# Semaphore waits and weight-split lookahead at the sweep and loop boundaries of the fused long-convolution and LoRA-MLP kernel (adapter selection on GpSimd, Scalar and Vector sweep loops)

A Trainium2 kernel in raw Bass, reviewed for correctness before it was run.

## The reference

~~~python
import numpy as np
import jax
import jax.numpy as jnp
def _softmax(x, axis=-1):
    return jax.nn.softmax(x, axis=axis)
def _gelu(x):
    return jax.nn.gelu(x, approximate=True)
def _silu(x):
    return jax.nn.silu(x)
def _sigmoid(x):
    return jax.nn.sigmoid(x)
def _layernorm(x, axis=-1, eps=1e-05):
    m = jnp.mean(x, axis=axis, keepdims=True)
    v = jnp.var(x, axis=axis, keepdims=True)
    return (x - m) / jnp.sqrt(v + eps)
def _scatter_add(tgt, idx, src, axis=0):
    return tgt.at[idx].add(src)
def _segment_sum(src, seg, n):
    return jax.ops.segment_sum(src, seg, n)
kernel_name = 'mk_cond_resid_d2_seqx_r4_2b70ec'
def setup_inputs(seed: int=0):
    np.random.seed(seed)
    _w = jnp.asarray
    def _rec_inputs():
        import jax
        import jax.numpy as jnp
        _rk = jax.random.key(seed)
        x = -0.0003929 + 0.9999 * jax.random.normal(jax.random.fold_in(_rk, 1), (32, 64, 1024), jnp.float32)
        _lenS = 64 - jax.random.randint(jax.random.fold_in(_rk, 7), (32,), 0, max(1, 64 // 4) + 1, jnp.int32)
        _lenS2 = 64 - jax.random.randint(jax.random.fold_in(_rk, 8), (32,), 0, max(1, 64 // 4) + 1, jnp.int32)
        itok_B_8_3872 = jax.random.randint(jax.random.fold_in(_rk, 11), (32,), 8, 3873, jnp.int32)
        itok_B_2_6 = jax.random.randint(jax.random.fold_in(_rk, 12), (32,), 2, 7, jnp.int32)
        return (x, itok_B_8_3872, itok_B_2_6)
    x, itok_B_8_3872, itok_B_2_6 = _rec_inputs()
    def _L0_cond_setup():
        import math
        import jax, jax.numpy as jnp
        import numpy as np
        H, N, B, L = (64, 64, 16, 1024)
        DT_MIN, DT_MAX = (0.001, 0.1)
        def _get_kernel(log_dt, C, log_A_real, A_imag, length):
            Cc = C[..., 0] + 1j * C[..., 1]
            dt = jnp.exp(log_dt)
            A = -jnp.exp(log_A_real) + 1j * A_imag
            dtA = A * dt[:, None]
            P = dtA[:, :, None] * jnp.arange(length, dtype=jnp.float32)
            Cs = Cc * (jnp.exp(dtA) - 1.0) / A
            K = 2.0 * jnp.einsum('hn,hnl->hl', Cs, jnp.exp(P)).real
            return K
        key = jax.random.key(seed)
        ks = jax.random.split(key, 6)
        u = jax.random.normal(ks[0], (B, H, L), dtype=jnp.float32)
        length = jax.random.randint(ks[1], (B,), 0, L)
        log_dt = jax.random.uniform(ks[2], (H,), dtype=jnp.float32) * (math.log(DT_MAX) - math.log(DT_MIN)) + math.log(DT_MIN)
        C = jax.random.normal(ks[3], (H, N, 2), dtype=jnp.float32)
        log_A_real = jnp.log(0.5 * jnp.ones((H, N), dtype=jnp.float32))
        A_imag = math.pi * jnp.broadcast_to(jnp.arange(N, dtype=jnp.float32), (H, N))
        D = jax.random.normal(ks[4], (H,), dtype=jnp.float32)
        return {'u': u, 'length': length, 'log_dt': log_dt, 'C': C, 'log_A_real': log_A_real, 'A_imag': A_imag, 'D': D}
    _L0_cond_all = _L0_cond_setup()
    _L0_cond_in = {k: v for k, v in _L0_cond_all.items() if k in ('log_dt', 'C', 'log_A_real', 'A_imag', 'D')}
    del _L0_cond_all
    def _L1_cond_setup():
        import jax, jax.numpy as jnp
        import numpy as np
        B, N, H, F = (4, 128, 1024, 2752)
        L, R, RANK = (1, 16, 16)
        SCALE = 0.5
        key = jax.random.key(seed)
        ks = jax.random.split(key, 12)
        nrm = lambda k, shape, fan: jax.random.normal(k, shape, jnp.float32) * fan ** (-0.5)
        inp = {'x': jax.random.normal(ks[0], (B, N, H), jnp.float32), 'W_gate': nrm(ks[1], (F, H), H), 'W_up': nrm(ks[2], (F, H), H), 'W_down': nrm(ks[3], (H, F), F), 'A_gate': nrm(ks[4], (L, R, RANK, H), H), 'B_gate': nrm(ks[5], (L, R, F, RANK), RANK), 'A_up': nrm(ks[6], (L, R, RANK, H), H), 'B_up': nrm(ks[7], (L, R, F, RANK), RANK), 'A_down': nrm(ks[8], (L, R, RANK, F), F), 'B_down': nrm(ks[9], (L, R, H, RANK), RANK), 'lora_indices': jax.random.randint(ks[10], (B,), 0, R), 'layer_idx': 0}
        return inp
    _L1_cond_all = _L1_cond_setup()
    _L1_cond_in = {k: v for k, v in _L1_cond_all.items() if k in ('W_gate', 'W_up', 'W_down', 'A_gate', 'B_gate', 'A_up', 'B_up', 'A_down', 'B_down')}
    del _L1_cond_all
    return {'x': x, 'itok_B_8_3872': itok_B_8_3872, 'itok_B_2_6': itok_B_2_6, 'L0_cond_log_dt': _L0_cond_in['log_dt'], 'L0_cond_C': _L0_cond_in['C'], 'L0_cond_log_A_real': _L0_cond_in['log_A_real'], 'L0_cond_A_imag': _L0_cond_in['A_imag'], 'L0_cond_D': _L0_cond_in['D'], 'L1_cond_W_gate': _L1_cond_in['W_gate'], 'L1_cond_W_up': _L1_cond_in['W_up'], 'L1_cond_W_down': _L1_cond_in['W_down'], 'L1_cond_A_gate': _L1_cond_in['A_gate'], 'L1_cond_B_gate': _L1_cond_in['B_gate'], 'L1_cond_A_up': _L1_cond_in['A_up'], 'L1_cond_B_up': _L1_cond_in['B_up'], 'L1_cond_A_down': _L1_cond_in['A_down'], 'L1_cond_B_down': _L1_cond_in['B_down']}
def reference(x, itok_B_8_3872, itok_B_2_6, L0_cond_log_dt, L0_cond_C, L0_cond_log_A_real, L0_cond_A_imag, L0_cond_D, L1_cond_W_gate, L1_cond_W_up, L1_cond_W_down, L1_cond_A_gate, L1_cond_B_gate, L1_cond_A_up, L1_cond_B_up, L1_cond_A_down, L1_cond_B_down):
    import jax
    import jax.numpy as jnp
    def _L0_cond_ref(u, length, log_dt, C, log_A_real, A_imag, D):
        import math
        import jax, jax.numpy as jnp
        import numpy as np
        H, N, B, L = (64, 64, 16, 1024)
        DT_MIN, DT_MAX = (0.001, 0.1)
        def _get_kernel(log_dt, C, log_A_real, A_imag, length):
            Cc = C[..., 0] + 1j * C[..., 1]
            dt = jnp.exp(log_dt)
            A = -jnp.exp(log_A_real) + 1j * A_imag
            dtA = A * dt[:, None]
            P = dtA[:, :, None] * jnp.arange(length, dtype=jnp.float32)
            Cs = Cc * (jnp.exp(dtA) - 1.0) / A
            K = 2.0 * jnp.einsum('hn,hnl->hl', Cs, jnp.exp(P)).real
            return K
        Bq, Hq, Lq = u.shape
        mask = (jnp.arange(Lq) < length[:, None]).astype(u.dtype)
        u_m = u * mask[:, None, :]
        kernel = _get_kernel(log_dt, C, log_A_real, A_imag, Lq)
        n = 2 * Lq
        k_f = jnp.fft.rfft(kernel, n=n)
        u_f = jnp.fft.rfft(u_m, n=n)
        y = jnp.fft.irfft(u_f * k_f, n=n)[..., :Lq]
        y = y + u_m * D[:, None]
        return y * mask[:, None, :]
    def _L1_cond_ref(x, W_gate, W_up, W_down, A_gate, B_gate, A_up, B_up, A_down, B_down, lora_indices, layer_idx):
        import jax, jax.numpy as jnp
        import numpy as np
        B, N, H, F = (4, 128, 1024, 2752)
        L, R, RANK = (1, 16, 16)
        SCALE = 0.5
        def lora_add(base, inp, A, B):
            Ab = A[layer_idx][lora_indices]
            Bb = B[layer_idx][lora_indices]
            t = jnp.einsum('bri,bni->bnr', Ab, inp)
            return base + jnp.einsum('bor,bnr->bno', Bb, t) * SCALE
        gate = lora_add(jnp.einsum('bnh,fh->bnf', x, W_gate), x, A_gate, B_gate)
        up = lora_add(jnp.einsum('bnh,fh->bnf', x, W_up), x, A_up, B_up)
        act = jax.nn.silu(gate) * up
        down = lora_add(jnp.einsum('bnf,hf->bnh', act, W_down), act, A_down, B_down)
        return down
    x = x + _L0_cond_ref(x, itok_B_8_3872, L0_cond_log_dt, L0_cond_C, L0_cond_log_A_real, L0_cond_A_imag, L0_cond_D)
    x = x + _L1_cond_ref(x, L1_cond_W_gate, L1_cond_W_up, L1_cond_W_down, L1_cond_A_gate, L1_cond_B_gate, L1_cond_A_up, L1_cond_B_up, L1_cond_A_down, L1_cond_B_down, itok_B_2_6, 0)
    return x
_drawn_inputs = setup_inputs
def setup_inputs(seed=0):
    import zlib
    import numpy as np
    out = dict(_drawn_inputs(seed))
    spreads = {'L0_cond_log_A_real': (-0.6931471824645996, 0.2)}
    factors = {}
    for name, (base, spread) in spreads.items():
        noise = np.random.default_rng([zlib.crc32(name.encode()), seed]).standard_normal(out[name].shape)
        drawn = base * np.exp(spread * noise) if base else spread * noise
        out[name] = jnp.asarray(drawn.astype(out[name].dtype))
    for name, factor in factors.items():
        out[name] = (out[name] * factor).astype(out[name].dtype)
    return out
~~~

## The kernel before

This version passed the check below.

Parts that the change does not touch are left out, as marked.

~~~python
from contextlib import ExitStack
import numpy as np
import concourse.bass as bass
from concourse import mybir
F32 = mybir.dt.float32
F32R = mybir.dt.float32r
I32 = mybir.dt.int32
ALU = mybir.AluOpType
ACT = mybir.ActivationFunctionType
P = 128
B, H, L = 32, 64, 1024
F = 2752
R, RANK = 16, 16
C = L // P
G = 8
BG = B // G
SW = 4
T = B * H // SW
HB = H * BG
FT = F // P
FR = F - FT * P
KT = FT + 1
NS = 64
NA = 32
KPAD = P + L
HG = 8
NG = H // HG
NTT = 4
NCV = 4
GU0 = 3
TD0 = GU0 + 2 * FT
DN0 = TD0 + 3
UNITS = DN0 + 3 * C
NSLOT = 3
UW = 10
assert UNITS % NSLOT == 0 and GU0 % NSLOT == 0 and (2 * FT) % 6 == 0
GUT = C + 1
TDT = (8, 8, 6)
DNT = (8, 8, 7)
EV_TG, EV_TU, EV_L, EV_GU, EV_TD, EV_Y = 0, 1, 2, 3, 3 + FT, 5 + FT
EVS = EV_Y + C
HIS = 4 + FT
SIL = 2 + FT
GATHERS = 17
ACS = 1 + FT
CA, CB, CPOS, CMASK, CPH, CAL, CBE, CNAL = 0, 32, 64, 72, 80, 81, 82, 83
NC_ = 84
MAGIC = 12582912.0
TWO_PI = 6.283185307179586
PI_A = 6.28125
PI_B = 1014 / 2 ** 19
PI_C = TWO_PI - PI_A - PI_B
LN_A = 0.693359375
LN_B = 0.6931471805599453 - LN_A
SIN_SCALE = float(np.nextafter(np.float32(TWO_PI), np.float32(0)))
def build(nc, xt_d, xn_d, idx_d, len_d, par_d, cst_d, wgu_d, wl_d, bgu_d, wd_d, wdl_d, bd_d,
          ag_d, au_d, ad_d, out_d):
    k_d = nc.dram_tensor("k_pad", [H, KPAD], F32, kind="Internal")
    x1_d = nc.dram_tensor("x1_keep", [P, G, C, HB], F32, kind="Internal").ap()
    bgs_d = nc.dram_tensor("bgu_sel", [SW, FT + 1, P, 2 * P], F32, kind="Internal").ap()
    bds_d = nc.dram_tensor("bd_sel", [SW, C, P, 2, P], F32, kind="Internal").ap()
    ags_d = nc.dram_tensor("a_gate_sel", [SW, P, C * P], F32, kind="Internal").ap()
    aus_d = nc.dram_tensor("a_up_sel", [SW, P, C * P], F32, kind="Internal").ap()
    ads_d = nc.dram_tensor("a_down_sel", [SW, P, KT * P], F32, kind="Internal").ap()
    k_ap = k_d.ap()
    with ExitStack() as ctx:
        START = (nc.sbuf_base + 31) // 32 * 32
        ARENA = 206 * 1024
        ctx.enter_context(nc.sbuf_tensor("arena", [P, ARENA], mybir.dt.uint8))
# ... lines 70 to 77 left out
        common = Region(START)
        raw = common.take("raw", [NSLOT, UW * P])
        whi = common.take("whi", [NSLOT, UW * P], F32R)
        wlo = common.take("wlo", [NSLOT, UW * P], F32R)
        cst = common.take("cst", [NC_])
        idx = common.take("idx", [2 * B], I32)
# ... lines 84 to 93 left out
        zero = a.take("zero", [P])
        sm = {n: a.take("sm_" + n, [2 * H if n in ("z", "ek", "er", "ep", "es") else H]) for n in (
            "z", "ek", "er", "ep", "es", "dre", "dim", "r", "rc", "v", "kk", "cs", "sn", "ed", "er1", "ei",
            "nr", "ni", "u1", "u2", "u3", "u4", "ar", "den", "c1", "c2")}
# ... lines 98 to 118 left out
        ps = [ctx.enter_context(nc.psum_tensor(f"ps{i}", [P, 512], F32)) for i in range(8)]
        def sem(name):
            return ctx.enter_context(nc.semaphore(name))
# ... lines 122 to 141 left out
        s_bg = sem("s_bg")
        s_al = sem("s_al")
        s_acp = sem("s_acp")
        s_ast = sem("s_ast")
        s_raw = [sem(f"s_raw{i}") for i in range(NSLOT)]
        s_whi = sem("s_whi")
        s_wlo = sem("s_wlo")
        s_unit = sem("s_unit")
        s_ev = sem("s_ev")
        s_hi = sem("s_hi")
        s_sil = sem("s_sil")
# ... lines 153 to 157 left out
        s_xres = [sem(f"s_xres{i}") for i in range(2)]
        s_out = [sem(f"s_out{i}") for i in range(2)]
        block = ctx.enter_context(nc.Block())
        @block.sync
        def _(sp):
# ... lines 163 to 183 left out
            with sp.Fori(1, NG) as g:
                sp.wait_ge(s_kst, 16 * (g + 1))
                for i in range(HG):
                    sp.wait_ge(s_conv, HG * g + i - NTT + 1)
                    toeplitz(HG * g + i, i % NTT)
                    if i % NTT == 0:
                        sp.wait_ge(s_x1, HG * g + i - NTT)
                        residual(2 * g + i // NTT, i // NTT)
            def load(j, m, first, second, n0):
                slot = m % NSLOT
                if n0 is not None:
                    sp.wait_ge(s_wlo, n0 - NSLOT + 1)
                for dst, src in (first, second):
                    sp.dma_start(raw[:, slot, dst[0] * P:dst[1] * P], src).then_inc(s_raw[slot], 16)
            def head_units(j, n0):
                sp.wait_ge(s_bg, 16 * GATHERS * (j + 1))
                for m, src in ((0, ags_d), (1, aus_d)):
                    load(j, m, ((0, 4), src[j, :, 0:4 * P]), ((4, 8), src[j, :, 4 * P:8 * P]),
                         None if n0 is None else n0 + m)
                load(j, 2, ((0, 8), wl_d), ((8, 10), bgs_d[j, FT]), None if n0 is None else n0 + 2)
            def body_units(j):
                n0 = UNITS * j
                with sp.Fori(0, FT // 3) as t:
                    for q in range(6):
                        half = q % 2
                        load(j, GU0 + q,
                             ((0, 8), wgu_d[3 * t + q // 2, :, half * C * P:(half + 1) * C * P]),
                             ((8, 9), bgs_d[j, 3 * t + q // 2, :, half * P:(half + 1) * P]),
                             n0 + GU0 + 6 * t + q)
                k0 = 0
                for u, k in enumerate(TDT):
                    load(j, TD0 + u, ((0, 4), ads_d[j, :, k0 * P:(k0 + 4) * P]),
                         ((4, k), ads_d[j, :, (k0 + 4) * P:(k0 + k) * P]), n0 + TD0 + u)
                    k0 += k
                with sp.Fori(0, C) as c:
                    for u in range(3):
                        n = n0 + DN0 + 3 * c + u
                        if u < 2:
                            load(j, DN0 + u, ((0, 4), wd_d[c, :, u * 8 * P:(u * 8 + 4) * P]),
                                 ((4, 8), wd_d[c, :, (u * 8 + 4) * P:(u + 1) * 8 * P]), n)
                        else:
                            load(j, DN0 + u, ((0, 5), wd_d[c, :, 16 * P:21 * P]),
                                 ((5, 7), bds_d[j, c].rearrange("p g n -> p (g n)")), n)
            sp.wait_ge(s_ast, 16 * 3 * SW)
            head_units(0, None)
            with sp.Fori(0, SW - 1) as j:
                body_units(j)
                head_units(j + 1, UNITS * (j + 1))
            body_units(SW - 1)
        @block.gpsimd
        def _(pool):
            pool.memset(zero[:, :], 0.0).then_inc(s_zero, 1)
            pool.wait_ge(s_idx, 16)
            pool.wait_ge(s_xt, 16 * 4)
            def gather_b(j):
                pool.dma_start(bds_d[j, :, 0:FR, :, :], wdl_d).then_inc(s_bg, 16)
                for b8 in range(8):
                    r = pool.value_load(idx[0:1, bass.ds(8 * j + b8, 1)], min_val=0, max_val=R - 1)
                    pool.dma_start(bgs_d[j, :, b8 * RANK:(b8 + 1) * RANK, :], bgu_d[r]).then_inc(s_bg, 16)
                    p0 = FR + (b8 % BG) * RANK
                    pool.dma_start(bds_d[j, :, p0:p0 + RANK, b8 // BG, :], bd_d[r]).then_inc(s_bg, 16)
            gather_b(0)
            for m, (src, dst, kt) in enumerate(((ag_d, ags_d, C), (au_d, aus_d, C), (ad_d, ads_d, KT))):
                if m:
                    pool.wait_ge(s_ast, 16 * SW * m)
                pool.dma_start(a_all[:, 0:kt, :], src).then_inc(s_al, 16)
                pool.wait_ge(s_al, 16 * (m + 1))
                with pool.Fori(0, SW) as j:
                    pool.wait_ge(s_ast, 16 * (SW * m + j))
                    sel = a_sel[:, 0:kt * P].rearrange("p (k n) -> p k n", n=P)
                    for b8 in range(8):
                        r = pool.value_load(idx[0:1, bass.ds(8 * j + b8, 1)], min_val=0, max_val=R - 1)
                        pool.tensor_copy(sel[:, :, b8 * RANK:(b8 + 1) * RANK],
                                         a_all[:, 0:kt, bass.ds(r * RANK, RANK)]).then_inc(s_acp, 1)
                    pool.wait_ge(s_acp, 8 * (SW * m + j + 1))
                    pool.wait_ge(s_al, 16 * (m + 1))
                    pool.dma_start(dst[j], a_sel[:, 0:kt * P]).then_inc(s_ast, 16)
            pool.wait_ge(s_ast, 16 * 3 * SW)
            pool.wait_ge(s_x1, H)
            for j in range(SW):
                pool.dma_start(x1_d[:, 2 * j:2 * j + 2],
                               xt[:, 2 * j:2 * j + 2].rearrange("p g c h b -> p g c (h b)")).then_inc(s_x1st, 16)
            with pool.Fori(1, SW) as j:
                pool.wait_ge(s_bg, 16 * GATHERS * j)
                pool.wait_ge(s_x1st, 16 * SW)
                gather_b(j)
        @block.tensor
        def _(pe):
            def k_group(g):
                pe.wait_ge(s_tab, g + 1)
                for i in range(HG):
                    last = nc.tensor.matmul(ps[7][0:NA, i * NA:(i + 1) * NA], tb["gg"][:, i, :], tb["e2"][:, i, :],
                                            start=True, stop=True)
                last.then_inc(s_kmm, 1)
            def conv(h, slot, wait, first=False):
                pe.wait_ge(s_tt[slot], wait)
                if not first:
                    pe.wait_ge(s_cev, h - NCV + 1)
                for d in range(C):
                    mov = xt[:, :, 0:C - d, h, :].rearrange("p g c b -> p c g b")
                    last = nc.tensor.matmul(ps[slot][:, d * B:C * B], tt[:, slot, d * P:(d + 1) * P], mov,
                                            start=(d == 0), stop=(d == C - 1), skip_group_check=True)
                last.then_inc(s_conv, 1)
            k_group(0)
            k_group(1)
            pe.wait_ge(s_xt, 16 * 4)
            for h in range(NTT):
                conv(h, h, 16, first=True)
            for h in range(NTT, HG):
                conv(h, h % NTT, 32)
            k_group(2)
            with pe.Fori(1, NG - 2) as g:
                for i in range(HG):
                    conv(HG * g + i, i % NTT, 16 * (2 * g + i // NTT + 1))
                k_group(g + 2)
            for g in (NG - 2, NG - 1):
                for i in range(HG):
                    conv(HG * g + i, i % NTT, 16 * (2 * g + i // NTT + 1))
            def passes(out, slot, k, hi, lo, start, stop, rows=P):
                w_hi = whi[0:rows, slot, k * P:(k + 1) * P]
                w_lo = wlo[0:rows, slot, k * P:(k + 1) * P]
                nc.tensor.matmul(out, w_hi, hi, start=start, stop=False, skip_group_check=True)
                nc.tensor.matmul(out, w_hi, lo, start=False, stop=False, skip_group_check=True)
                return nc.tensor.matmul(out, w_lo, hi, start=False, stop=stop, skip_group_check=True)
            def x_tiles(bank, slot, stop):
                for k in range(C):
                    last = passes(ps[bank][:, :], slot, k, xhi[:, k, :], xlo[:, k, :], k == 0, stop and k == C - 1)
                return last
            def sweep(j):
                n0 = UNITS * j
                for m in range(2):
                    pe.wait_ge(s_wlo, n0 + m + 1)
                    for k in range(C):
                        if m == 0:
                            pe.wait_ge(s_xlo, C * j + k + 1)
                        last = passes(ps[m][:, :], m, k, xhi[:, k, :], xlo[:, k, :], k == 0, k == C - 1)
                    last.then_inc(s_unit, 1)
                pe.wait_ge(s_wlo, n0 + 3)
                x_tiles(2, 2, False)
                pe.wait_ge(s_t, 3 * j + 2)
                passes(ps[2][:, :], 2, 8, tghi[:, 0, :], tglo[:, 0, :], False, False)
                passes(ps[2][:, :], 2, 9, tghi[:, 1, :], tglo[:, 1, :], False, True).then_inc(s_unit, 1)
                with pe.Fori(0, FT // 3) as t:
                    for q in range(6):
                        bank, slot = (GU0 + q) % 6, q % NSLOT
                        pe.wait_ge(s_wlo, n0 + GU0 + 6 * t + q + 1)
                        if q % 2 == 0:
                            pe.wait_ge(s_ev, EVS * j + 3 * t + q // 2 + 1)
                        x_tiles(bank, slot, False)
                        passes(ps[bank][:, :], slot, C, tghi[:, q % 2, :], tglo[:, q % 2, :],
                               False, True).then_inc(s_unit, 1)
                k0 = 0
                for u, kt in enumerate(TDT):
                    pe.wait_ge(s_wlo, n0 + TD0 + u + 1)
                    pe.wait_ge(s_act, ACS * j + min(k0 + kt + 1, ACS))
                    for k in range(kt):
                        kk, rows = k0 + k, P if k0 + k < FT else FR
                        last = passes(ps[6][:, :], u, k, acthi[0:rows, kk, :], actlo[0:rows, kk, :],
                                      kk == 0, kk == FT, rows)
                    last.then_inc(s_unit, 1)
                    k0 += kt
                def output(c, bank):
                    for u, kt in enumerate(DNT):
                        pe.wait_ge(s_wlo, n0 + DN0 + 3 * c + u + 1)
                        if u == 0:
                            pe.wait_ge(s_ev, EVS * j + EV_Y + c - 1)
                        for k in range(min(kt, FT - 8 * u)):
                            last = passes(ps[bank][:, :], u, k, acthi[:, 8 * u + k, :], actlo[:, 8 * u + k, :],
                                          u + k == 0, False)
                        if u == 2:
                            pe.wait_ge(s_t, 3 * j + 3)
                            for g in range(2):
                                cols = slice(g * HB, (g + 1) * HB)
                                last = passes(ps[bank][:, cols], u, 5 + g, acthi[:, FT, cols], actlo[:, FT, cols],
                                              False, True)
                        last.then_inc(s_unit, 1)
                with pe.Fori(0, C // 2) as c2:
                    output(2 * c2, 7)
                    output(2 * c2 + 1, 6)
            with pe.Fori(0, SW) as j:
                sweep(j)
        @block.scalar
        def _(act):
            act.wait_ge(s_small, 1)
            nc.scalar.activation(sm["sn"][:, :], sm["r"][:, :], ACT.Sin, scale=SIN_SCALE).then_inc(s_smallA, 1)
            nc.scalar.activation(sm["cs"][:, :], sm["rc"][:, :], ACT.Sin, scale=SIN_SCALE).then_inc(s_smallA, 1)
            def tables(g):
                act.wait_ge(s_arg, g + 1)
                nc.scalar.activation(tb["m1"][:], tb["q1"][:], ACT.Exp).then_inc(s_trig, 1)
                nc.scalar.activation(tb["m2"][:], tb["q2"][:], ACT.Exp).then_inc(s_trig, 1)
                nc.scalar.activation(tb["s1"][:], tb["f"][:], ACT.Sin, scale=SIN_SCALE).then_inc(s_trig, 1)
                nc.scalar.activation(tb["co1"][:], tb["fc"][:], ACT.Sin, scale=SIN_SCALE).then_inc(s_trig, 1)
                nc.scalar.activation(tb["s2"][:], tb["f3"][:], ACT.Sin, scale=SIN_SCALE).then_inc(s_trig, 1)
                act.wait_ge(s_ksb, g + 1)
                dst = k_ap[bass.ds(HG * g, HG), P:KPAD].rearrange("h (a b) -> a h b", b=NA)
                act.dma_start(dst, ksb[0:NA, :, :]).then_inc(s_kst, 16)
                act.wait_ge(s_kst, 16 * (g + 1))
            with act.Fori(0, NG) as g:
                tables(g)
            def split_hi(unit, m, cols, first=False):
                loads, n = unit
                slot = m % NSLOT
                act.wait_ge(s_raw[slot], loads)
                if not first:
                    act.wait_ge(s_unit, n - NSLOT + 1)
                nc.scalar.activation(whi[:, slot, 0:cols * P], raw[:, slot, 0:cols * P], ACT.Copy).then_inc(s_whi, 1)
            def unit(j, m, t=0):
                return (UNITS // NSLOT * 32 * j + 32 * (m // NSLOT + 1) + 64 * t, UNITS * j + m + 6 * t)
            def t_hi(j, e):
                act.wait_ge(s_ev, EVS * j + e + 1)
                nc.scalar.activation(tghi[:, e, :], atmp[:, e, :], ACT.Copy).then_inc(s_hi, 1)
            def act_hi(j, ev, k, slot, rows=P):
                act.wait_ge(s_ev, ev + 1)
                nc.scalar.activation(acthi[0:rows, bass.ds(k, 1), :].rearrange("p a n -> p (a n)"),
                                     atmp[0:rows, slot, :], ACT.Copy).then_inc(s_hi, 1)
            def x_hi(c, src):
                nc.scalar.activation(xhi[:, c, :], src, ACT.Copy).then_inc(s_xhi, 1)
            def x1_chunk(j, c):
                return x1_d[:, bass.ds(2 * j, 2), c, :]
            def by_group(tile):
                return tile.rearrange("p (g n) -> p g n", g=2)
            def residual_in(j, c):
                act.wait_ge(s_ev, EVS * j + (EV_Y + c - 1 if c >= 2 else 0))
                act.dma_start(by_group(xres[:, c % 2, :]), x1_chunk(j, c)).then_inc(s_xres[c % 2], 16)
            def next_x_in(j, c):
                act.wait_ge(s_xlo, C * (j + 1) + max(c - 1, 0))
                act.dma_start(by_group(xstage[:, c % 2, :]), x1_chunk(j + 1, c)).then_inc(s_xst[c % 2], 16)
            def store(j, c):
                act.wait_ge(s_ev, EVS * j + EV_Y + c + 1)
                act.dma_start(out_d[:, bass.ds(2 * j, 2), c, :],
                              by_group(ostage[:, c % 2, :])).then_inc(s_out[c % 2], 16)
            def steps_gu(j, t, look):
                for q in range(6):
                    m = GU0 + 1 + q
                    look(m + 2, t)
                    act.wait_ge(s_unit, UNITS * j + m + 6 * t)
                    i3, bank = q // 2, (GU0 + q) % 6
                    if q % 2 == 0:
                        nc.scalar.activation(sg[:, i3, :], ps[bank][:, :], ACT.Silu).then_inc(s_sil, 1)
                    else:
                        act_hi(j, EVS * j + EV_GU + 3 * t + i3, 3 * t + i3, i3)
            def sweep(j, last):
                def look(m, t=0):
                    if m < UNITS:
                        cols = (GUT if m < TD0 else TDT[m - TD0] if m < DN0 else DNT[(m - DN0) % 3])
                        cols = UW if m == 2 else C if m < 2 else cols
                        split_hi(unit(j, m, t), m, cols)
                    elif not last:
                        split_hi(unit(j + 1, m - UNITS), m, C)
                look(2)
                act.wait_ge(s_unit, UNITS * j + 1)
                look(3)
                t_hi(j, 0)
                look(4)
                t_hi(j, 1)
                look(5)
                act.wait_ge(s_unit, UNITS * j + 3)
                nc.scalar.activation(sg[0:FR, 2, :], ps[2][0:FR, :], ACT.Silu).then_inc(s_sil, 1)
                nc.scalar.activation(upc[0:FR, :], ps[2][FR:P, :], ACT.Copy).then_inc(s_sil, 1)
                act.wait_ge(s_x1st, 16 * SW)
                act_hi(j, EVS * j + EV_L, FT, 2, FR)
                with act.Fori(0, FT // 3 - 1) as t:
                    steps_gu(j, t, look)
                steps_gu(j, FT // 3 - 1, lambda m, t: look(m + 6 * t))
                for m in (46, 47, 48):
                    look(m + 2)
                act.wait_ge(s_ev, EVS * j + EV_TD + 2)
                nc.scalar.activation(acthi[FR:P, FT, :], atmp[FR:P, 0, :], ACT.Copy).then_inc(s_hi, 1)
                for c in range(2):
                    residual_in(j, c)
                    if not last:
                        next_x_in(j, c)
                for c in range(C):
                    look(DN0 + 3 * c + 3)
                    if c:
                        store(j, c - 1)
                    if c and c + 1 < C:
                        residual_in(j, c + 1)
                        if not last:
                            next_x_in(j, c + 1)
                    if not last:
                        act.wait_ge(s_xst[c % 2], 16 * (C // 2) * j + 16 * (c // 2 + 1))
                        x_hi(c, xstage[:, c % 2, :])
                    for m in range(DN0 + 3 * c + 4, min(DN0 + 3 * c + 6, UNITS + 2)):
                        look(m)
                store(j, C - 1)
            act.wait_ge(s_x1, H)
            act.wait_ge(s_ast, 16 * 3 * SW)
            for c in range(C):
                x_hi(c, xt[:, 0:2, c, :, :].rearrange("p g h b -> p g (h b)"))
                if c < 2:
                    split_hi(unit(0, c), c, C, first=True)
            with act.Fori(0, SW - 1) as j:
                sweep(j, False)
            sweep(SW - 1, True)
            for i in range(2):
                act.wait_ge(s_out[i], 16 * SW * C // 2)
        @block.vector
        def _(dve):
            V = nc.vector
            count = [0]
            def link(ins):
                count[0] += 1
                ins.then_inc(s_chain, 1)
                dve.wait_ge(s_chain, count[0])
            dve.wait_ge(s_in, 16 * 3)
            def exp(dst, z, n):
                k, r, p, s = (sm[x][:, 0:n] for x in ("ek", "er", "ep", "es"))
                link(V.tensor_scalar(p, z, 88.0, -87.0, ALU.min, ALU.max))
                link(V.tensor_scalar(k, p, 1.4426950408889634, MAGIC, ALU.mult, ALU.add))
                link(V.tensor_scalar(k, k, MAGIC, None, ALU.subtract))
                link(V.scalar_tensor_tensor(r, k, -LN_A, p, ALU.mult, ALU.add))
                link(V.scalar_tensor_tensor(r, k, -LN_B, r, ALU.mult, ALU.add))
                link(V.tensor_scalar(p, r, 1.0 / 5040, 1.0 / 720, ALU.mult, ALU.add))
                for f in (120, 24, 6, 2, 1):
                    link(V.tensor_tensor(p, p, r, ALU.mult))
                    link(V.tensor_scalar(p, p, 1.0 / f, None, ALU.add))
                link(V.tensor_tensor(p, p, r, ALU.mult))
                link(V.tensor_scalar(p, p, 1.0, None, ALU.add))
                link(V.tensor_scalar(s, k, 127.0, None, ALU.add))
                link(V.tensor_copy(eki[:, 0:n], s))
                link(V.tensor_scalar(eki[:, 0:n], eki[:, 0:n], 23, None, ALU.logical_shift_left))
                link(V.tensor_tensor(dst, p, eki[:, 0:n].bitcast(F32), ALU.mult))
            dt, are = sm["z"][:, 0:H], sm["z"][:, H:2 * H]
            exp(sm["z"][:, :], par[:, 0:2, :].rearrange("p a h -> p (a h)"), 2 * H)
            link(V.tensor_scalar(sm["ar"][:], are, -1.0, None, ALU.mult))
            link(V.tensor_tensor(sm["dre"][:], sm["ar"][:], dt, ALU.mult))
            link(V.tensor_tensor(sm["dim"][:], par[:, 2, :], dt, ALU.mult))
            kk, v, r, rc = (sm[x][:] for x in ("kk", "v", "r", "rc"))
            link(V.tensor_scalar(kk, sm["dim"][:], 1.0 / TWO_PI, MAGIC, ALU.mult, ALU.add))
            link(V.tensor_scalar(kk, kk, MAGIC, None, ALU.subtract))
            link(V.scalar_tensor_tensor(v, kk, -PI_A, sm["dim"][:], ALU.mult, ALU.add))
            link(V.scalar_tensor_tensor(v, kk, -PI_B, v, ALU.mult, ALU.add))
            link(V.scalar_tensor_tensor(v, kk, -PI_C, v, ALU.mult, ALU.add))
            link(V.tensor_scalar(v, v, 1.0 / TWO_PI, None, ALU.mult))
            link(V.tensor_scalar(kk, v, MAGIC, MAGIC, ALU.add, ALU.subtract))
# ... lines 520 to 558 left out
            STEPS = 18
# ... lines 560 to 605 left out
            k_out(0, False)
            tables(1, True)
            k_out(1, True)
            dve.wait_ge(s_xt, 16 * 4)
            with dve.Fori(0, NG - 2) as g:
                for i in range(NTT):
                    evacuate(HG * g + i, i, 0, 16 * (g + 1))
                tables(g + 2, True)
                for i in range(NTT, HG):
                    evacuate(HG * g + i, i % NTT, 1, 16 * (g + 1))
                k_out(g + 2, True)
            with dve.Fori(NG - 2, NG) as g:
                for i in range(HG):
                    evacuate(HG * g + i, i % NTT, i // NTT, 16 * (g + 1))
            def split_lo(n, m, cols):
                slot = m % NSLOT
                dve.wait_ge(s_whi, n + 1)
                V.tensor_tensor(wlo[:, slot, 0:cols * P], raw[:, slot, 0:cols * P],
                                whi[:, slot, 0:cols * P].bitcast(F32), ALU.subtract).then_inc(s_wlo, 1)
            def x_lo(n, c, src):
                dve.wait_ge(s_xhi, n)
                V.tensor_tensor(xlo[:, c, :], src, xhi[:, c, :].bitcast(F32), ALU.subtract).then_inc(s_xlo, 1)
            lmask = cst[:, CMASK:CMASK + 8].rearrange("p (g b) -> p g b", g=2)
            def evac_t(j, m):
                dve.wait_ge(s_unit, UNITS * j + m + 1)
                for g in range(2):
                    cols = slice(g * HB, (g + 1) * HB)
                    ins = V.tensor_tensor(atmp[:, m, cols].rearrange("p (h b) -> p h b", b=BG),
                                          ps[m][:, cols].rearrange("p (h b) -> p h b", b=BG),
                                          lmask[:, g:g + 1, :].broadcast_to([P, H, BG]), ALU.mult)
                ins.then_inc(s_ev, 1)
                dve.wait_ge(s_hi, HIS * j + m + 1)
                V.tensor_tensor(tglo[:, m, :], atmp[:, m, :], tghi[:, m, :].bitcast(F32),
                                ALU.subtract).then_inc(s_t, 1)
            def act_lo(hi_count, k, slot, rows=P):
                dve.wait_ge(s_hi, hi_count)
                one = bass.ds(k, 1)
                V.tensor_tensor(actlo[0:rows, one, :].rearrange("p a n -> p (a n)"), atmp[0:rows, slot, :],
                                acthi[0:rows, one, :].rearrange("p a n -> p (a n)").bitcast(F32),
                                ALU.subtract).then_inc(s_act, 1)
            def steps_gu(j, t, look):
                for q in range(6):
                    m = GU0 + 1 + q
                    look(m + 2, t)
                    if q % 2:
                        i3, bank = q // 2, (GU0 + q) % 6
                        dve.wait_ge(s_unit, UNITS * j + m + 6 * t)
                        dve.wait_ge(s_sil, SIL * j + 2 + 3 * t + i3 + 1)
                        V.tensor_tensor(atmp[:, i3, :], sg[:, i3, :], ps[bank][:, :], ALU.mult).then_inc(s_ev, 1)
                        act_lo(HIS * j + 3 + 3 * t + i3 + 1, 3 * t + i3, i3)
            def sweep(j, last):
                def look(m, t=0):
                    if m < UNITS:
                        cols = (GUT if m < TD0 else TDT[m - TD0] if m < DN0 else DNT[(m - DN0) % 3])
                        cols = UW if m == 2 else C if m < 2 else cols
                        split_lo(UNITS * j + m + 6 * t, m, cols)
                    elif not last:
                        split_lo(UNITS * j + m, m, C)
                look(2)
                look(3)
                evac_t(j, 0)
                look(4)
                evac_t(j, 1)
                look(5)
                dve.wait_ge(s_sil, SIL * j + 2)
                V.tensor_tensor(atmp[0:FR, 2, :], sg[0:FR, 2, :], upc[0:FR, :], ALU.mult).then_inc(s_ev, 1)
                act_lo(HIS * j + 3, FT, 2, FR)
                with dve.Fori(0, FT // 3 - 1) as t:
                    steps_gu(j, t, look)
                steps_gu(j, FT // 3 - 1, lambda m, t: look(m + 6 * t))
                for m in (46, 47, 48):
                    look(m + 2)
                dve.wait_ge(s_unit, UNITS * j + DN0)
                for g in range(2):
                    rows, cols = slice(g * FR, (g + 1) * FR), slice(g * HB, (g + 1) * HB)
                    V.tensor_tensor(atmp[FR:P, 0, cols].rearrange("p (h b) -> p h b", b=BG),
                                    ps[6][rows, cols].rearrange("p (h b) -> p h b", b=BG),
                                    lmask[rows, g:g + 1, :].broadcast_to([FR, H, BG]), ALU.mult).then_inc(s_ev, 1)
                dve.wait_ge(s_hi, HIS * j + HIS)
                V.tensor_tensor(actlo[FR:P, FT, :], atmp[FR:P, 0, :], acthi[FR:P, FT, :].bitcast(F32),
                                ALU.subtract).then_inc(s_t, 1)
                for c in range(C):
                    if not last:
                        x_lo(C * (j + 1) + c + 1, c, xstage[:, c % 2, :])
                    for m in range(DN0 + 3 * c + 1, DN0 + 3 * c + 4):
                        if m + 2 < UNITS + 2:
                            look(m + 2)
                    dve.wait_ge(s_unit, UNITS * j + DN0 + 3 * c + 3)
                    dve.wait_ge(s_xres[c % 2], 16 * (C // 2) * j + 16 * (c // 2 + 1))
                    dve.wait_ge(s_out[c % 2], 16 * (C // 2) * j + 16 * (c // 2))
                    V.tensor_tensor(ostage[:, c % 2, :], ps[7 - c % 2][:, :], xres[:, c % 2, :],
                                    ALU.add).then_inc(s_ev, 1)
            dve.wait_ge(s_x1, H)
            for c in range(C):
                x_lo(c + 1, c, xt[:, 0:2, c, :, :].rearrange("p g h b -> p g (h b)"))
                if c < 2:
                    split_lo(c, c, C)
            with dve.Fori(0, SW - 1) as j:
                sweep(j, False)
            sweep(SW - 1, True)
def constants():
    p = np.arange(P)
    cst = np.zeros((P, NC_), np.float32)
    cst[:, CA:CA + NA] = NA * np.arange(NA)
    cst[:, CB:CB + NA] = np.arange(NA)
    cst[:, CPOS:CPOS + C] = P * np.arange(C)[None, :] + p[:, None]
    cst[:, CMASK:CMASK + 8] = 0.5 * (p[:, None] // RANK == np.arange(8)[None, :])
    cst[:, CPH] = np.where(p < NS, 0.25, 0.0)
    cst[:, CAL] = np.where(p < NS, 2.0, 0.0)
    cst[:, CBE] = np.where(p < NS, 0.0, -2.0)
    cst[:, CNAL] = -cst[:, CAL]
    return cst
def layouts(x, itok_B_8_3872, itok_B_2_6, L0_cond_log_dt, L0_cond_C, L0_cond_log_A_real, L0_cond_A_imag,
            L0_cond_D, L1_cond_W_gate, L1_cond_W_up, L1_cond_W_down, L1_cond_A_gate, L1_cond_B_gate,
            L1_cond_A_up, L1_cond_B_up, L1_cond_A_down, L1_cond_B_down):
    c = np.ascontiguousarray
    a = {}
    xs = np.asarray(x).reshape(G, BG, H, C, P).transpose(4, 0, 3, 2, 1)
    a["xt"] = c(xs[::-1])
    a["xn"] = c(xs.transpose(3, 0, 2, 1, 4).reshape(H // NTT, NTT, P, C * B).transpose(0, 2, 1, 3))
    a["idx"] = c(np.asarray(itok_B_2_6).reshape(1, B))
    a["len"] = c(np.asarray(itok_B_8_3872).reshape(1, B))
    rows = lambda v: np.broadcast_to(np.asarray(v)[None, :], (P, H))
    twice = lambda m: np.concatenate([np.asarray(m).T, np.asarray(m).T], 0)
    Cc = np.asarray(L0_cond_C)
    a["par"] = c(np.stack([rows(L0_cond_log_dt), twice(L0_cond_log_A_real), twice(L0_cond_A_imag),
                           twice(Cc[..., 0]), twice(Cc[..., 1]), rows(L0_cond_D)], 1))
    a["cst"] = constants()
    FW = FT * P
    tiles = lambda w: np.asarray(w)[:FW].reshape(FT, P, C, P).transpose(0, 3, 2, 1).reshape(FT, P, C * P)
    wg, wu = np.asarray(L1_cond_W_gate), np.asarray(L1_cond_W_up)
    a["wgu"] = c(np.concatenate([tiles(wg), tiles(wu)], 2))
    rest = lambda w: w[FW:].reshape(FR, C, P).transpose(2, 1, 0)
    a["wl"] = c(np.concatenate([rest(wg), rest(wu)], 2).reshape(P, C * P))
    bg, bu = (np.asarray(v)[0].transpose(0, 2, 1) for v in (L1_cond_B_gate, L1_cond_B_up))
    bgu = np.zeros((R, FT + 1, RANK, 2 * P), np.float32)
    for n, v in enumerate((bg, bu)):
        bgu[:, :FT, :, n * P:(n + 1) * P] = v[:, :, :FW].reshape(R, RANK, FT, P).transpose(0, 2, 1, 3)
    bgu[:, FT, :, 0:FR] = bg[:, :, FW:]
    bgu[:, FT, :, P + FR:2 * P] = bu[:, :, FW:]
    a["bgu"] = bgu
# ... lines 747 to 760 left out
ORDER = ("xt", "xn", "idx", "len", "par", "cst", "wgu", "wl", "bgu", "wd", "wdl", "bd", "ag", "au", "ad")
def program(arrays):
    import concourse.bacc as bacc
    nc = bacc.Bacc("TRN2", target_bir_lowering=False, num_devices=1)
    args = [nc.dram_tensor(n, arrays[n].shape, mybir.dt.from_np(arrays[n].dtype), kind="ExternalInput").ap()
            for n in ORDER]
    out = nc.dram_tensor("out", (P, G, C, HB), F32, kind="ExternalOutput").ap()
# ... lines 768 to 777 left out
~~~

## The change

The kernel streams 72 weight units per sweep through three slots, splits each into a high and a low float32r part, and multiplies them on TensorE over four sweeps. The change removes the waits whose target is zero on the first trip and states each dependency at the end of the trip that creates it. The split of head unit 2 moves from the start of a sweep to the tail of the one before, and to the prologue for the first sweep, so all three head units are handled alike. The adapter-selection loop and the output staging now drain their own DMAs before the next trip begins.

~~~diff
--- before.py
+++ after.py
@@ -248,17 +248,18 @@
                     pool.wait_ge(s_ast, 16 * SW * m)
                 pool.dma_start(a_all[:, 0:kt, :], src).then_inc(s_al, 16)
                 pool.wait_ge(s_al, 16 * (m + 1))
                 with pool.Fori(0, SW) as j:
-                    pool.wait_ge(s_ast, 16 * (SW * m + j))
                     sel = a_sel[:, 0:kt * P].rearrange("p (k n) -> p k n", n=P)
                     for b8 in range(8):
                         r = pool.value_load(idx[0:1, bass.ds(8 * j + b8, 1)], min_val=0, max_val=R - 1)
                         pool.tensor_copy(sel[:, :, b8 * RANK:(b8 + 1) * RANK],
                                          a_all[:, 0:kt, bass.ds(r * RANK, RANK)]).then_inc(s_acp, 1)
                     pool.wait_ge(s_acp, 8 * (SW * m + j + 1))
                     pool.wait_ge(s_al, 16 * (m + 1))
                     pool.dma_start(dst[j], a_sel[:, 0:kt * P]).then_inc(s_ast, 16)
+                    pool.wait_ge(s_ast, 16 * (SW * m + j + 1))
+                    pool.wait_ge(s_al, 16 * (m + 1))
             pool.wait_ge(s_ast, 16 * 3 * SW)
             pool.wait_ge(s_x1, H)
             for j in range(SW):
                 pool.dma_start(x1_d[:, 2 * j:2 * j + 2],
@@ -402,9 +403,10 @@
                 return x1_d[:, bass.ds(2 * j, 2), c, :]
             def by_group(tile):
                 return tile.rearrange("p (g n) -> p g n", g=2)
             def residual_in(j, c):
-                act.wait_ge(s_ev, EVS * j + (EV_Y + c - 1 if c >= 2 else 0))
+                if c >= 2:
+                    act.wait_ge(s_ev, EVS * j + EV_Y + c - 1)
                 act.dma_start(by_group(xres[:, c % 2, :]), x1_chunk(j, c)).then_inc(s_xres[c % 2], 16)
             def next_x_in(j, c):
                 act.wait_ge(s_xlo, C * (j + 1) + max(c - 1, 0))
                 act.dma_start(by_group(xstage[:, c % 2, :]), x1_chunk(j + 1, c)).then_inc(s_xst[c % 2], 16)
@@ -425,13 +427,11 @@
             def sweep(j, last):
                 def look(m, t=0):
                     if m < UNITS:
                         cols = (GUT if m < TD0 else TDT[m - TD0] if m < DN0 else DNT[(m - DN0) % 3])
-                        cols = UW if m == 2 else C if m < 2 else cols
                         split_hi(unit(j, m, t), m, cols)
                     elif not last:
-                        split_hi(unit(j + 1, m - UNITS), m, C)
-                look(2)
+                        split_hi(unit(j + 1, m - UNITS), m, C if m < UNITS + 2 else UW)
                 act.wait_ge(s_unit, UNITS * j + 1)
                 look(3)
                 t_hi(j, 0)
                 look(4)
@@ -463,17 +463,17 @@
                             next_x_in(j, c + 1)
                     if not last:
                         act.wait_ge(s_xst[c % 2], 16 * (C // 2) * j + 16 * (c // 2 + 1))
                         x_hi(c, xstage[:, c % 2, :])
-                    for m in range(DN0 + 3 * c + 4, min(DN0 + 3 * c + 6, UNITS + 2)):
+                    for m in range(DN0 + 3 * c + 4, DN0 + 3 * c + 6):
                         look(m)
                 store(j, C - 1)
             act.wait_ge(s_x1, H)
             act.wait_ge(s_ast, 16 * 3 * SW)
             for c in range(C):
                 x_hi(c, xt[:, 0:2, c, :, :].rearrange("p g h b -> p g (h b)"))
-                if c < 2:
-                    split_hi(unit(0, c), c, C, first=True)
+                if c < NSLOT:
+                    split_hi(unit(0, c), c, C if c < 2 else UW, first=True)
             with act.Fori(0, SW - 1) as j:
                 sweep(j, False)
             sweep(SW - 1, True)
             for i in range(2):
@@ -656,13 +656,11 @@
             def sweep(j, last):
                 def look(m, t=0):
                     if m < UNITS:
                         cols = (GUT if m < TD0 else TDT[m - TD0] if m < DN0 else DNT[(m - DN0) % 3])
-                        cols = UW if m == 2 else C if m < 2 else cols
                         split_lo(UNITS * j + m + 6 * t, m, cols)
                     elif not last:
-                        split_lo(UNITS * j + m, m, C)
-                look(2)
+                        split_lo(UNITS * j + m, m, C if m < UNITS + 2 else UW)
                 look(3)
                 evac_t(j, 0)
                 look(4)
                 evac_t(j, 1)
@@ -686,21 +684,24 @@
                                 ALU.subtract).then_inc(s_t, 1)
                 for c in range(C):
                     if not last:
                         x_lo(C * (j + 1) + c + 1, c, xstage[:, c % 2, :])
-                    for m in range(DN0 + 3 * c + 1, DN0 + 3 * c + 4):
-                        if m + 2 < UNITS + 2:
-                            look(m + 2)
+                    for m in range(DN0 + 3 * c + 3, DN0 + 3 * c + 6):
+                        look(m)
                     dve.wait_ge(s_unit, UNITS * j + DN0 + 3 * c + 3)
                     dve.wait_ge(s_xres[c % 2], 16 * (C // 2) * j + 16 * (c // 2 + 1))
-                    dve.wait_ge(s_out[c % 2], 16 * (C // 2) * j + 16 * (c // 2))
+                    if c >= 2:
+                        dve.wait_ge(s_out[c % 2], 16 * (C // 2) * j + 16 * (c // 2))
                     V.tensor_tensor(ostage[:, c % 2, :], ps[7 - c % 2][:, :], xres[:, c % 2, :],
                                     ALU.add).then_inc(s_ev, 1)
+                if not last:
+                    for i in range(2):
+                        dve.wait_ge(s_out[i], 16 * (C // 2) * (j + 1))
             dve.wait_ge(s_x1, H)
             for c in range(C):
                 x_lo(c + 1, c, xt[:, 0:2, c, :, :].rearrange("p g h b -> p g (h b)"))
-                if c < 2:
-                    split_lo(c, c, C)
+                if c < NSLOT:
+                    split_lo(c, c, C if c < 2 else UW)
             with dve.Fori(0, SW - 1) as j:
                 sweep(j, False)
             sweep(SW - 1, True)
 def constants():
~~~

## The check

The check is the build for the chip, then a run in the instruction-level simulator with its race detector on. The run must end, and the outputs must be finite and agree with the reference within bounds. The ways it can end:

A. it passes
B. a data race: two accesses to the same memory (SBUF, PSUM or DRAM) that nothing orders, a PSUM bank conflict among them
C. a semaphore race: a wait that different increments can meet, or an increment or clear that is not ordered with a wait and can change what the wait sees
D. deadlock or hang: instructions wait on each other for ever, whether the build finds the cycle, the simulator stops, or the run times out
E. NaN or inf turns up in an output or on the way
F. wrong values: finite, but they differ from the reference by more than the check allows
G. a read of memory that was never written or still holds another tile's data, or an access out of bounds
H. the build refuses the kernel: no space, an operand or instruction that the hardware rules do not allow, or a check of the builder such as low-precision accumulation
I. the chip stops the program with an error

## The review, before the run

Constants: FT=21, UNITS=72, TD0=45, DN0=48, EVS=34, EV_Y=26, EV_TD=24, C=8.

**Lookahead order and counts.** The prologue now splits units 0, 1 and 2. A sweep then calls look(3), look(4), look(5). `steps_gu` gives 6..41 in the loop and 42..47 in the unrolled trip, then 48..50. The tail gives DN0+3c+3..DN0+3c+5, which is 51..74. Nothing is skipped or repeated, on Scalar or on Vector. In the last sweep 72..74 fall through `elif not last`. Thus `s_whi` and `s_wlo` still count units in order, and PE's `pe.wait_ge(s_wlo, n0 + 3)` is met by unit 2.

**Unit 74 (next sweep's unit 2).** Its slot is 74 % 3 = 2. `unit(j + 1, 2)` asks for `s_raw[2]` at 768(j+1)+32, which is 24 units of two DMAs per sweep plus this one. It also asks for `s_unit` at 72(j+1), so PE has finished unit 71, the previous user of `whi` and `wlo` slot 2. Vector inherits that through `s_whi`. The width is UW=10, and the load fills tiles 0..8 and 8..10, so no unwritten bytes are read. In the prologue `first=True` drops only a wait for zero.

**Deadlock over the earlier split: the place that deserves the least trust.** At c=7 Vector waits for split_hi(74) before it evacuates y7. Scalar needs PE to finish unit 71.
- PE's output(7) needs `s_ev` at 34j+26+6, which is y5, plus wlo of 69..71, which Vector did at c=6. It does not need y7.
- SP loads unit 74 once `s_wlo` reaches 72(j+1), also done at c=6. Once the sweeps run, the `s_bg` gather depends only on GpSimd.
- Scalar's store(6) before it needs y6, done at c=6.
- store(7) follows look(74) and needs y7, which follows split_lo(74).

The chain has no cycle. At the next start, look(5) needs PE's unit 2, which needs `s_t` at 3j+2; Vector produces that in evac_t(1), before its own look(5).

**ostage.** Vector skips the `s_out` wait for c<2 but ends each non-last sweep with `dve.wait_ge(s_out[i], 16 * (C // 2) * (j + 1))`. Four stores per parity give 64 per sweep, so stores 6 and 7 have landed before reuse. store(7) needs only y7, which precedes this wait. The next increment needs y0 or y1 of the following sweep, so it cannot meet this wait early.

**xres.** `residual_in` for c<2 loses its wait for 34j. Scalar has already passed `EVS * j + EV_TD + 2` = 34j+26. Should that wait hold only the activation behind it, store(j-1,7) already held the issuing sequencer until 34(j-1)+34 = 34j, exactly the removed value. The y6 and y7 reads are therefore ordered before the new DMA writes. Reads of `x1_d` remain behind `s_x1st`; the removed wait gave nothing there on trip 0.

**GpSimd adapter loop.** The wait `s_ast >= 16*(SW*m+j)` at the top becomes `16*(SW*m+j+1)` after the DMA. One store is in flight at a time, and the next copies into `a_sel` still follow its completion. Between values of m, the copies out of `a_all` are covered by `s_acp`, and the next load by the end wait and by `if m`. The extra `s_al` wait is already satisfied.

**PSUM.** PE may start unit 2 on ps[2] before y7 leaves ps[6]. ps[2] was last read by the final gate/up product, before the later `s_wlo` increments. ps[6] is next written by the down-LoRA units, behind waits on `s_ev` and `s_act` of the new sweep, which follow y7. No bank is shared.

**Safe in a line each.** `xhi`, `xlo`, `xstage`, `tghi` and `tglo` keep their ordering. `raw` slot 2 is reloaded for unit 5 only after `s_wlo` reaches 72(j+1)+3. Dropping the m<3 width cases is right because look starts at 3. The arithmetic is untouched.

Chances: A 0.91, B 0.03, C 0.02, D 0.02, E 0.002, F 0.005, G 0.003, H 0.007, I 0.003.

Forecast: A.

## The result

The version passed the check.

## An earlier try

An earlier version of this change failed with a data race:

~~~text
RaceCondition: Single-core race (core 0)
WRITE(whi_50) without proper synchronization with prior op WRITE(whi_50) which is Activation instruction #212, but this WRITE is only synchronized with Activation instructions through #207.
Prior Instruction I-3383 : ACT Activation wait:S[s_unit]>=R[Activation_tmp_3364] out=[dt.float32r@whi_50_set+2560:[[3840, 128], [1, 1280]]] in=[dt.float32@raw_49_set+2560:[[3840, 128], [1, 1280]], 0, 1, 0] func=ActivationFunctionType.Copy  update:S[s_whi]++1
Current Instruction I-3386 : ACT Activation wait:S[s_unit]>=R[Activation_tmp_3364] out=[dt.float32r@whi_50_set+2560:[[3840, 128], [1, 1280]]] in=[dt.float32@raw_49_set+2560:[[3840, 128], [1, 1280]], 0, 1, 0] func=ActivationFunctionType.Copy  update:S[s_whi]++1
~~~

From that version to this one:

~~~diff
--- before.py
+++ after.py
@@ -460,19 +460,18 @@
                     if c and c + 1 < C:
                         residual_in(j, c + 1)
                         if not last:
                             next_x_in(j, c + 1)
                     if not last:
                         act.wait_ge(s_xst[c % 2], 16 * (C // 2) * j + 16 * (c // 2 + 1))
                         x_hi(c, xstage[:, c % 2, :])
                     for m in range(DN0 + 3 * c + 4, DN0 + 3 * c + 6):
                         look(m)
-                look(UNITS + 2)
                 store(j, C - 1)
             act.wait_ge(s_x1, H)
             act.wait_ge(s_ast, 16 * 3 * SW)
             for c in range(C):
                 x_hi(c, xt[:, 0:2, c, :, :].rearrange("p g h b -> p g (h b)"))
                 if c < NSLOT:
                     split_hi(unit(0, c), c, C if c < 2 else UW, first=True)
             with act.Fori(0, SW - 1) as j:
                 sweep(j, False)
@@ -682,20 +681,18 @@
                                     lmask[rows, g:g + 1, :].broadcast_to([FR, H, BG]), ALU.mult).then_inc(s_ev, 1)
                 dve.wait_ge(s_hi, HIS * j + HIS)
                 V.tensor_tensor(actlo[FR:P, FT, :], atmp[FR:P, 0, :], acthi[FR:P, FT, :].bitcast(F32),
                                 ALU.subtract).then_inc(s_t, 1)
                 for c in range(C):
                     if not last:
                         x_lo(C * (j + 1) + c + 1, c, xstage[:, c % 2, :])
                     for m in range(DN0 + 3 * c + 3, DN0 + 3 * c + 6):
                         look(m)
-                    if c == C - 1:
-                        look(UNITS + 2)
                     dve.wait_ge(s_unit, UNITS * j + DN0 + 3 * c + 3)
                     dve.wait_ge(s_xres[c % 2], 16 * (C // 2) * j + 16 * (c // 2 + 1))
                     if c >= 2:
                         dve.wait_ge(s_out[c % 2], 16 * (C // 2) * j + 16 * (c // 2))
                     V.tensor_tensor(ostage[:, c % 2, :], ps[7 - c % 2][:, :], xres[:, c % 2, :],
                                     ALU.add).then_inc(s_ev, 1)
                 if not last:
                     for i in range(2):
                         dve.wait_ge(s_out[i], 16 * (C // 2) * (j + 1))
~~~

## Which parts matter

Each of these was run through the same check:

- the change without its part at lines 252 to 252 (from `pool.wait_ge(s_ast, 16 * (SW * m + j))`) of the kernel before: passed the check
- the change without its part at lines 261 to 406 (from `pool.wait_ge(s_ast, 16 * 3 * SW)`) of the kernel before: failed with a data race ("RaceCondition: Single-core race (core 0) / WRITE(a_sel_111) without proper synchronization with prior op READ(a_sel_111) that updates s_ast to 16, but this WRITE only waited on s_ast >= 0. The prior op is SDMA packets on SWDGE queue 0 (qPoolDynamic) engines 0,1,2,3,4,5,6,7,8,9,10,11,12,13,14,15 (#18 on engine 0). / Prior Instruction I-1029 :  PL DMACopy out=[dt.float32@a_gate_sel_set:R[Pool_tmp_1027][[1024, 128], [1, 1024]], R64[Pool_bcreg1_lo:Pool_bcreg1_hi]] in=[dt.float32@a_sel_111_set:[[2816, 128], [1, 1024]], R64[Pool_bcreg1_lo:Pool_bcreg1_hi]] queu")
- the change without its part at lines 690 to 702 (from `for m in range(DN0 + 3 * c + 1, DN0 + 3 * c + 4):`) of the kernel before: read memory that it had not written, or went out of bounds ("RuntimeError: Attempt to read data for sbuf tensor wlo_51 (id: 9) accessed memory that's uninitialized")

## Why

**One split per unit, in order.** `s_whi` and `s_wlo` are plain counts, so each unit must be split exactly once, in unit order, on Scalar and on Vector. The prologue now splits units 0, 1 and 2 (`if c < NSLOT:`). A sweep then calls `look(3)` to `look(5)`, 6 to 47 in `steps_gu`, and 48 to 50. The output loop adds 51 to 74: Scalar by `look(DN0 + 3 * c + 3)` and `range(DN0 + 3 * c + 4, DN0 + 3 * c + 6)`, Vector by `range(DN0 + 3 * c + 3, DN0 + 3 * c + 6)`. At c=7 these ranges already end at 74, which is `UNITS + 2`.

The earlier try kept those ranges and added `look(UNITS + 2)` on both engines, so unit 74 was split twice. The tool reports two identical Activation writes to `whi` at offset 2560. That is slot 2, since a slot holds 10*128 = 1280 elements. Normally two writes of one slot are ordered through PE: Scalar waits on `s_unit`, PE waited on `s_wlo`, and Vector waited on `s_whi`. A second split of the same unit repeats the same `s_unit` target, so nothing orders it after the first. By the code the extra increment would also have put `s_whi` and `s_wlo` one further ahead with each non-last sweep; the tool stopped before that showed.

The opposite slip also fails. Without the part at lines 690 to 702, Vector never splits unit 2 in the prologue, and its sweep starts at `look(3)`. The split of unit 3 then brings `s_wlo` to 3. That meets `pe.wait_ge(s_wlo, n0 + 3)`, and PE reads `wlo` slot 2, which nobody has written. The tool reports the uninitialized read of `wlo`. A count cannot tell which unit it counted.

**Timing of the moved split.** For unit 74 Scalar waits for `s_unit` at 72(j+1), so PE has finished unit 71, the last user of slot 2. PE can reach that point: output(7) needs y5, which Vector evacuates at c=5, and the splits of units 69 to 71, which Vector does at c=6. There is no cycle, and the passing run agrees.

**a_sel.** Each trip rewrites the buffer that the previous trip's DMA reads. With the top wait removed, `pool.wait_ge(s_ast, 16 * (SW * m + j + 1))` after the store orders the two. Without the part at lines 261 to 406 the check finds a race: a write of `a_sel` against the store that brings `s_ast` to 16, the first one. Keeping the old top wait beside the new ones passes, and so does this version without it, so with the new waits in place the check does not need it.

**ostage and xres.** Vector's new waits at the end of a non-last sweep cover the four stores per parity, 64 per sweep. They let the `s_out` wait go for c<2. The wait in `store(j, C - 1)` is for y7, which Vector issues before those waits. For xres, the wait for `EVS * j + EV_TD + 2` = 34j+26 stands before `residual_in(j, 0)` in Scalar's program and exceeds the removed target of 34j; should it hold only the activation behind it, the DMA of `store(j - 1, C - 1)`, issued earlier by the same engine, waited for exactly 34j.

**Not settled.** The part at lines 261 to 406 holds both the GpSimd waits and the `residual_in` edit, and its run stopped on `a_sel`. The second wait on `s_al` was not tried alone. The end-of-sweep `s_out` waits, and the Scalar side of the split move without its Vector side, were not run by themselves.

## On a chip

The pass shows one modelled timing, ordering as the race detector sees it, and values within the check's bounds; no chip run is shown. By the code, `a_sel` and `ostage` reuse rests on waits for the full count of 16 per DMA with one DMA in flight per semaphore, which the Trainium skill's page "DMA: Bandwidth & Descriptors" gives as the condition for all data having landed. How the chip rounds the float32r high parts written by ScalarE is covered by nothing shown.

## The review in hindsight

The forecast was right. The deciding step was the listing of units ending in "Nothing is skipped or repeated, on Scalar or on Vector", with 51..74 worked out from the loop bounds. The earlier try broke exactly that by repeating unit 74, and the run without lines 690 to 702 broke it by skipping unit 2. The `a_sel` paragraph also named the wait whose part, when left out, gave a race.

The review gave least trust to a deadlock over the earlier split. The failing neighbours were two races and an unwritten read, so the count of splits and the GpSimd end wait were the thinner places. The ring of waits was still worth closing, and its numbers hold (y5, wlo of 69..71, y7 before store(7)).

The sentence "drops only a wait for zero" stands in the paragraph on unit 2, for which it is exact. For units 0 and 1, where the kernel before already had `first=True`, the target would have been -2 and -1.

## What to carry to other kernels

When work moves across a loop boundary and semaphores count it, list the items of the prologue, one full trip and the tail, and check that each appears exactly once on every engine that counts it. One item too many wrote a slot again with no wait on its consumers in between, and one too few let the next item's increment satisfy a wait for data never written. When a wait moves from the top of a trip to its end, check that the new one covers the DMA issued in that same trip, because without the end waits here the next trip raced with the store.
